# A change to a kernel

A Trainium2 kernel in raw Bass. Each change is traced through the code before it is run; then its result is given, and at the end why.

## The inputs

From the reference program:

~~~python
kernel_name = 'mk_xattn_ffn_d2_seqx_r8_88d656'
~~~

The reference program's inputs, by name, type and shape:

~~~text
x: float32 [8, 128, 128]
ctx_1024: float32 [8, 128, 128]
L0_xattn_Wq: float32 [128, 128]
L0_xattn_Wk: float32 [128, 128]
L0_xattn_Wv: float32 [128, 128]
L0_xattn_gate: float32 [1, 16, 1, 1]
L0_xattn_ln_g: float32 [128]
L0_xattn_ln_b: float32 [128]
L0_xattn_Wp: float32 [128, 128]
L0_xattn_bp: float32 [128]
L0_ffn_router_weight: float32 [16, 128]
L0_ffn_router_bias: float32 [16]
L0_ffn_gate_up_proj: float32 [16, 128, 256]
L0_ffn_gate_up_bias: float32 [16, 256]
L0_ffn_down_proj: float32 [16, 128, 128]
L0_ffn_down_bias: float32 [16, 128]
L1_xattn_Wq: float32 [128, 128]
L1_xattn_Wk: float32 [128, 128]
L1_xattn_Wv: float32 [128, 128]
L1_xattn_Wo: float32 [128, 128]
L1_ffn_gate_w: float32 [128, 8]
L1_ffn_base_wgu: float32 [128, 704]
L1_ffn_base_wd: float32 [352, 128]
L1_ffn_exp_wgu: float32 [8, 128, 704]
L1_ffn_exp_wd: float32 [8, 352, 128]
~~~

## The kernel

This version passes the check below. Parts that the changes do not touch are left out, as marked.

~~~python
from contextlib import ExitStack
import concourse.bass as bass
import numpy as np
from concourse import mybir
F32 = mybir.dt.float32
F32R = mybir.dt.float32r
BF16 = mybir.dt.bfloat16
ALU = mybir.AluOpType
ACT = mybir.ActivationFunctionType
AX_X = mybir.AxisListType.X
P = 128
B = 8
D = 128
H = 16
HD = D // H
GH = 4
G = H // GH
SLOT = P // GH
HB = 4
HALVES = B // HB
HT = HB * P
T = B * P
KEYS = 2 * P
LN_EPS = 1e-5
SCALE = float(HD) ** -0.5
E0, TOP0 = 16, 4
F0 = 128
ALPHA, LIMIT = 1.702, 7.0
E1, TOP1 = 8, 2
F1 = 352
CH1 = [(0, 128), (128, 128), (256, 96)]
# ... lines 32 to 39 stand in the diff
W_WIDTH = {"wv0": D, "wp0": D, "wv1": D, "rw0": E0, "gw1": E1}
W_AT, _at = {}, 0
for _n in W_NAMES:
    W_AT[_n] = _at
    _at += W_WIDTH[_n]
W_LN = _at
W_WO = _at + 2
W_END = W_WO + G * D
R_GATE, R_BP, R_RB, R_END = 0, H, H + D, H + D + E0
def two_layers(nc, x, ctx_t, qk_w, small_w, consts, rows, down_bias, gu_bias, part_sel, ident_bf, experts0, experts1, out):
    with ExitStack() as ctx:
        def sb(name, shape, dt=F32):
            return ctx.enter_context(nc.sbuf_tensor(name, shape, dt))
        def sem(name):
            return ctx.enter_context(nc.semaphore(name))
        ps = ctx.enter_context(nc.psum_tensor("ps", [P, 8, 512], F32))
        resid = sb("resid", [P, B, D])
        ctx_sb = sb("ctx_sb", [P, T])
        qk_hi = sb("qk_hi", [P, 4, G * P], F32R)
        qk_lo = sb("qk_lo", [P, 4, G * P], F32R)
        small = sb("small", [P, W_END])
        cst = sb("cst", [P, C_END])
        row = sb("row", [1, R_END])
# ... lines 63 to 69 stand in the diff
        idb = sb("idb", [P, P], BF16)
        xn = sb("xn", [P, B, D])
        stats = sb("stats", [P, B, 6])
        mv = sb("mv", [P, B, 3])
        rvar = sb("rvar", [P, B])
        rstd = sb("rstd", [P, B])
        x_f = sb("x_f", [P, T])
        x_hi = sb("x_hi", [P, T], F32R)
        x_lo = sb("x_lo", [P, T], F32R)
        c_f = sb("c_f", [P, HT])
        c_hi = sb("c_hi", [P, HT], F32R)
        c_lo = sb("c_lo", [P, HT], F32R)
        vals = sb("vals", [P, 2, HB, H, SLOT])
# ... lines 83 to 89 stand in the diff
        shift = sb("shift", [P, SH, GH, P], F32R)
        rsum = sb("rsum", [P, HB, H])
# ... lines 92 to 100 stand in the diff
        score = [sb(f"score{k}", [P, B, E0 + 8]) for k in range(2)]
        kept = sb("kept", [P, B, E0 + 8])
        tokw = sb("tokw", [P, B, E0])
        tokr = sb("tokr", [P, 2, B, E0])
        wparts = sb("wparts", [P, B, P], BF16)
        wt_bf = sb("wt_bf", [P, T], BF16)
        exp_f = sb("exp_f", [P, 2, 2 * F1])
        exp_d = sb("exp_d", [P, 2, 3 * D])
        exp_hi = sb("exp_hi", [P, 2, 2 * F1], F32R)
# ... lines 110 to 122 stand in the diff
        wt_f = room[:, 5, :]
        glu1 = room[:, 1:3, :].rearrange("p a (s n) -> p (a s) n", s=2)
        acc_sb = x_f
        ident = cst[:, C_ID:C_ID + P]
        qsel, ksel = cst[:, C_QSEL:C_QSEL + 1], cst[:, C_KSEL:C_KSEL + 1]
# ... lines 128 to 131 left out
        wo1 = small[:, W_WO:W_END].rearrange("p (g n) -> p g n", g=G)
        def sems(prefix, names):
            return {n: sem(prefix + n) for n in names.split()}
        loaded = sem("loaded")
        stored = sem("stored")
# ... lines 137 to 144 stand in the diff
            even, odd = stats[:, 0:n, 1:3], stats[:, 0:n, 4:6]
            for b in range(n):
                chain.step(dve.bn_stats(stats[:, b, :], src(b)))
            chain.sync()
            chain.step(dve.tensor_tensor(mv[:, 0:n, 0:2], even, odd, ALU.add))
            chain.step(dve.tensor_tensor(mv[:, 0:n, 2], even[:, :, 0], odd[:, :, 0], ALU.subtract))
            chain.sync()
            chain.step(dve.tensor_scalar(mv[:, 0:n, 1], mv[:, 0:n, 1], 1.0 / D, LN_EPS, ALU.mult, ALU.add))
            chain.step(dve.scalar_tensor_tensor(mv[:, 0:n, 2], mv[:, 0:n, 2], 0.25, mv[:, 0:n, 2], ALU.mult,
                                                ALU.mult))
            chain.step(dve.tensor_scalar(mv[:, 0:n, 0], mv[:, 0:n, 0], 0.5, None, ALU.mult))
            chain.sync()
            chain.step(dve.tensor_tensor(rvar[:, 0:n], mv[:, 0:n, 1], mv[:, 0:n, 2], ALU.add))
            chain.sync()
            dve.reciprocal(rvar[:, 0:n], rvar[:, 0:n]).then_inc(s[var], 1)
        class Chain:
            def __init__(self, eng, counter, base=0, per=None):
                self.eng, self.counter, self.base, self.per, self.n = eng, counter, base, per, 0
            def step(self, ins):
                self.n += 1
                ins.then_inc(self.counter, 1)
            def sync(self):
                self.eng.wait_ge(self.counter, self.base + self.n)
            def close(self):
                assert self.n == self.per, (self.n, self.per)
        block = ctx.enter_context(nc.Block())
# ... lines 171 to 176 stand in the diff
                sp.dma_start(exp_f[:, slot, 0:width], src[:, 0:width]).then_inc(ffn[k][f"wdma{slot}"], 16)
            if what != "gate_up":
                sp.dma_start(exp_d[:, slot, 0:d_width],
                             src[:, width:width + d_width]).then_inc(ffn[k][f"ddma{slot}"], 16)
        @block.sync
        def _(sp):
            for dst, src in ((resid[:], x.rearrange("b t d -> t b d")), (cst[:], consts), (qk_f, qk_w),
                             (ctx_sb[:], ctx_t), (small[:], small_w), (row[:], rows), (db0[:], down_bias), (biases[:], gu_bias),
                             (psel[:], part_sel), (idb[:], ident_bf)):
                sp.dma_start(dst, src).then_inc(loaded, 16)
            for e in range(2):
                fetch_expert(sp, 0, experts0[e], e)
            def block_queries(s, stk0, per_group):
                for g in range(G):
                    sp.wait_ge(s["stk"], stk0 + per_group * g + 1)
                    for j in range(GH):
                        rows_j = slice(SLOT * j, SLOT * (j + 1))
                        sp.dma_start(q_blk[rows_j, g, j, :].bitcast(F32),
                                     q_st[rows_j, g % 2, :].bitcast(F32)).then_inc(s[f"blk{g % 2}"], 16)
            def fetch_experts(k, experts, n):
                s = ffn[k]
                def gate_up(e, slot, src):
                    sp.wait_ge(s["wlo"], e - 1)
                    fetch_expert(sp, k, src, slot, "gate_up")
                def down(e, slot, src):
                    sp.wait_ge(s["wfree"], e - 1)
# ... lines 203 to 216 left out
            sp.wait_ge(ready["zeroed"], 1)
            with sp.Fori(0, HALVES) as i:
                block_queries(a0, i * (3 * G), 3)
# ... lines 220 to 227 stand in the diff
                    fetch_expert(sp, 1, experts1[e], e)
                fetch_experts(1, experts1, E1 + 1)
            last = [a0["res"], ffn[0]["res"], a1["res"], ffn[1]["res"]][STAGES - 1]
            per = [1, 1, 4, 1][STAGES - 1]
            for h in range(2):
                sp.wait_ge(last, per * (h + 1))
                sp.dma_start(out.rearrange("b t d -> t b d")[:, HB * h:HB * (h + 1), :],
                             resid[:, HB * h:HB * (h + 1), :]).then_inc(stored, 16)
            sp.wait_ge(stored, 32)
        LOADED = 16 * 10
        @block.gpsimd
        def _(pool):
# ... lines 240 to 243 left out
            pool.memset(vals[:], 0.0).then_inc(ready["ones"], 1)
            pool.wait_ge(ready["ones"], 2)
            pool.memset(vals[:, :, :, :, HD:HD + 1], 1.0).then_inc(ready["ones"], 1)
# ... lines 247 to 253 left out
            pool.memset(q_blk[:].bitcast(F32), 0.0).then_inc(ready["zeroed"], 1)
            pool.wait_ge(loaded, LOADED)
            with pool.Fori(0, HALVES) as i:
                for n in range(G * HB):
                    pool.wait_ge(a0["max"], i * 32 + 2 * n + 2)
                    if n >= SH:
                        pool.wait_ge(a0["st"], i * 32 + 2 * (n - SH + 1))
                    pool.tensor_tensor(shift[:, n % SH], ident.unsqueeze(1).to_broadcast([P, GH, P]),
                                       neg_max[:, n % SH, :].unsqueeze(2).to_broadcast([P, GH, P]),
                                       ALU.mult).then_inc(a0["shift"], 1)
            def low_parts(s, e, slot, width):
                pool.wait_ge(s["whi"], e + 1)
                pool.tensor_tensor(exp_lo[:, slot, 0:width], exp_f[:, slot, 0:width],
                                   exp_hi[:, slot, 0:width].bitcast(F32), ALU.subtract).then_inc(s["wlo"], 1)
            def weigh(s, n, e, h, unit, at):
                pool.wait_ge(s["glu"], n + 1)
                pool.wait_ge(s["wbc"], e * 2 + h + 1)
                pool.tensor_tensor(unit, unit, wbc[0:unit.shape[0], at, :], ALU.mult).then_inc(s["glw"], 1)
            if STAGES > 1:
# ... lines 273 to 280 left out
                with pool.Fori(0, E0 // 2 - 1) as i:
                    for slot in range(2):
                        expert0(i * 2 + slot, slot, False)
# ... lines 284 to 306 stand in the diff
                    low_parts(s, e, e, 2 * F1)
                def expert1(e, slot, last):
                    for h in range(2):
# ... lines 310 to 314 left out
                with pool.Fori(0, E1 // 2 - 1) as i:
# ... lines 316 to 320 left out
        def _(act):
            def copy(dst, src):
                return act.activation(dst, src, ACT.Copy)
            act.wait_ge(loaded, LOADED)
            act.activation(tanh_gate[:], row[:, R_GATE:R_GATE + H], ACT.Tanh).then_inc(ready["tanh"], 1)
            copy(negid[:], cst[:, C_NEG:C_NEG + P])
            copy(qk_hi[:], qk_f).then_inc(ready["qk_hi"], 1)
            def prelude(s, i, k):
                act.wait_ge(s["var"], i * k + 1)
                act.activation(rstd[:, 0:HB], rvar[:, 0:HB], ACT.Sqrt).then_inc(s["std"], 1)
                copy(c_f[:], ctx_sb[:, bass.ds(i * HT, HT)]).then_inc(s["ctxc"], 1)
                copy(c_hi[:], ctx_sb[:, bass.ds(i * HT, HT)]).then_inc(s["ctxc"], 1)
                act.wait_ge(s["xt"], i + 1)
                copy(x_f[:, 0:HT], ps[:, 0, :]).then_inc(s["xc"], 1)
                copy(x_hi[:, 0:HT], ps[:, 0, :]).then_inc(s["xc"], 1)
            def copy_values(s, base, c):
# ... lines 337 to 347 stand in the diff
                for c in range(2):
                    copy_values(s, i * 2, c)
                act.wait_ge(s["firstp"], i + 1)
                copy(first_b[:], ps[:, 3, :].rearrange("p (b d) -> p b d", b=HB)).then_inc(s["firstb"], 1)
                for n in range(3):
                    round_piece(s, i * 12, n)
                for n in range(G * HB):
                    g, b = divmod(n, HB)
                    for c in range(2):
                        act.wait_ge(s["st"], i * 32 + 2 * n + c + 1)
                        if n >= 2:
                            act.wait_ge(s["pv"], i * 16 + n - 1)
                        act.activation(probs[:, n % 2, c, :], ps[:, 4 + c, :], ACT.Exp,
                                       scale=SCALE).then_inc(s["exp"], 1)
                    for piece in pieces_at(n):
                        round_piece(s, i * 12, piece)
                    if g >= 1 and b == 1:
                        act.wait_ge(s["pv"], i * 16 + 4 * g)
                        copy(heads_t[:, g - 1, :], ps[:, 6 + (g - 1) % 2, :]).then_inc(s["ot"], 1)
                act.wait_ge(s["pv"], i * 16 + 16)
                copy(heads_t[:, G - 1, :], ps[:, 6 + (G - 1) % 2, :]).then_inc(s["ot"], 1)
                act.wait_ge(s["var2"], i + 1)
                act.activation(rstd[:, 0:HB], rvar[:, 0:HB], ACT.Sqrt).then_inc(s["std2"], 1)
                act.wait_ge(s["t2"], i + 1)
                act.activation(ln_t, ps[:, 6, :], ACT.Identity, bias=ln_b, scale=ln_g).then_inc(s["aff"], 1)
            def ffn_prelude(s, k):
                width = 2 * (F0, F1)[k]
                for e in range(2):
                    act.wait_ge(s[f"wdma{e}"], 16)
                    copy(exp_hi[:, e, 0:width], exp_f[:, e, 0:width]).then_inc(s["whi"], 1)
                act.wait_ge(s["var"], 1)
                act.activation(rstd[:], rvar[:], ACT.Sqrt).then_inc(s["std"], 1)
                act.wait_ge(s["xt"], 1)
                both = ps[:, 0:2, :].rearrange("p k n -> p (k n)")
                copy(x_f[:], both).then_inc(s["xc"], 1)
                copy(x_hi[:], both).then_inc(s["xc"], 1)
                act.wait_ge(s["lmax"], 1)
                e = (E0, E1)[k]
                act.activation(logit[:, :, 0:e], logit[:, :, 0:e], ACT.Exp).then_inc(s["e"], 1)
                act.wait_ge(s["wt"], 1)
                both = ps[:, 3:5, :].rearrange("p k n -> p (k n)")
                copy(wt_bf[:], both).then_inc(s["wtc"], 1)
                if k == 0:
                    copy(wt_f[:], both).then_inc(s["wtc"], 1)
            def high_parts(s, i, slot, k, units):
# ... lines 393 to 395 left out
                copy(exp_hi[:, slot, 0:width], exp_f[:, slot, 0:width]).then_inc(s["whi"], 1)
            def weights_copy(s, e, h, at):
                act.wait_ge(s["wb"], e * 2 + h + 1)
                copy(wbc[:, at, :], ps[:, 4 + h, :]).then_inc(s["wbc"], 1)
            def acc_copy(s):
                for h in range(2):
                    act.wait_ge(s["down"], h + 1)
                    copy(acc_sb[:, 512 * h:512 * (h + 1)], ps[:, 6 + h, :]).then_inc(s["acc"], 1)
            if STAGES > 1:
# ... lines 405 to 416 left out
                with act.Fori(0, E0 // 2 - 1) as i:
                    for slot in range(2):
                        expert0(i, slot, False)
                for slot in range(2):
                    expert0(E0 // 2 - 1, slot, True)
# ... lines 422 to 444 stand in the diff
                def silu(e, slot, h, c, m):
                    n = h * 3 + c
                    act.wait_ge(s["gu"], (e * 6 + n) * 2 + 1)
# ... lines 448 to 467 left out
        def _(dve):
            dve.wait_ge(loaded, LOADED)
            dve.wait_ge(ready["qk_hi"], 1)
            dve.tensor_tensor(qk_lo[:], qk_f, qk_hi[:].bitcast(F32), ALU.subtract).then_inc(ready["split"], 1)
            dve.tensor_scalar(up_b[:], biases[:, 1, :], 1.0, None, ALU.add)
            def normalised(s, chain, src, n, std, std_at, done):
                dve.wait_ge(s[std], std_at)
                for b in range(n):
                    dve.tensor_scalar(xn[:, b, :], src(b), mv[:, b, 0:1], rstd[:, b:b + 1], ALU.subtract,
                                      ALU.mult).then_inc(s[done], 1)
            def split_half(s, i):
                dve.wait_ge(s["ctxc"], i * 2 + 2)
                dve.tensor_tensor(c_lo[:], c_f[:], c_hi[:].bitcast(F32), ALU.subtract).then_inc(s["lo"], 1)
                dve.wait_ge(s["xc"], i * 2 + 2)
                dve.tensor_tensor(x_lo[:, 0:HT], x_f[:, 0:HT], x_hi[:, 0:HT].bitcast(F32),
                                  ALU.subtract).then_inc(s["lo"], 1)
            def stack_piece(s, base, per_group, n, blk, skip_first):
                g, kind = divmod(n, per_group)
                dve.wait_ge(s["rnd"], base + n + 1)
                src, hi = ps[:, n % 2, :], rnd[:, n % 2, :].bitcast(F32)
                if kind == 0:
                    if g >= 2:
                        dve.wait_ge(s[f"blk{g % 2}"], blk + 16 * GH * (g // 2))
                    dve.scalar_tensor_tensor(q_st[:, g % 2, :], hi, qsel, src, ALU.mult,
                                             ALU.add).then_inc(s["stk"], 1)
                else:
                    lead = 1 if skip_first and kind == 1 else 0
                    at = (kind - 1) * P
                    dve.scalar_tensor_tensor(
                        k_st[:, g, :, at + lead:at + P],
                        hi.rearrange("p (b k) -> p b k", b=HB)[:, :, lead:], ksel,
                        src.rearrange("p (b k) -> p b k", b=HB)[:, :, lead:], ALU.mult,
                        ALU.add).then_inc(s["stk"], 1)
            with dve.Fori(0, HALVES) as i:
                s = a0
                chain = Chain(dve, s["chain"], i * A0_CHAIN, A0_CHAIN)
                def tile_of_half(b):
                    return resid[:, bass.ds(i * HB + b, 1), :].rearrange("p o d -> p (o d)")
                layer_norm_stats(dve, s, tile_of_half, HB, chain, "var")
                normalised(s, chain, tile_of_half, HB, "std", i + 1, "norm")
# ... lines 508 to 542 left out
                half = resid[:, bass.ds(i * HB, HB), :]
# ... lines 544 to 547 left out
            def ffn_prelude(s, k):
# ... lines 549 to 554 left out
                dve.tensor_tensor(x_lo[:], x_f[:], x_hi[:].bitcast(F32), ALU.subtract).then_inc(s["lo"], 1)
# ... lines 556 to 589 left out
                for part in range(PARTS):
                    cols = wparts[:, :, E0 * part:E0 * part + e]
# ... lines 592 to 600 left out
            def ffn_residual(s):
                for h in range(2):
                    dve.wait_ge(s["tr"], h + 1)
                    half = resid[:, HB * h:HB * (h + 1), :]
                    dve.tensor_tensor(half, half, ps[:, h, :].rearrange("p (b d) -> p b d", b=HB),
                                      ALU.add).then_inc(s["res"], 1)
                dve.wait_ge(s["res"], 2)
            if STAGES > 1:
                s = ffn[0]
                ffn_prelude(s, 0)
                def clamp0(e, h, first=False):
                    at = bass.ds(e, 1)
# ... lines 613 to 620 left out
                def activate0(e, slot, h):
                    dve.wait_ge(s["glw"], e * 2 + h + 1)
                    dve.wait_ge(s["ua"], e * 2 + h + 1)
                    dve.scalar_tensor_tensor(act_f[:, 2 * slot + h, :], up_a[:, h, :], 1.0 - LIMIT,
                                             gate_a[:, h, :], ALU.max, ALU.mult).then_inc(s["act"], 1)
# ... lines 626 to 632 left out
                with dve.Fori(0, E0 // 2 - 1) as i:
                    for slot in range(2):
                        expert0(i * 2 + slot, slot, False)
                for slot in range(2):
# ... lines 637 to 673 stand in the diff
                def activate1(e, slot, h, c, m, routed):
                    n = h * 3 + c
                    at = (6 * slot + n) % 4
                    dve.wait_ge(s["gu"], (e * 6 + n) * 2 + 2)
                    dve.wait_ge(s["glw" if routed else "glu"], e * 6 + n + 1)
                    dve.tensor_tensor(act_f[0:m, at, :], glu1[0:m, at, :], ps[0:m, 2 + n % 2, :],
                                      ALU.mult).then_inc(s["act"], 1)
# ... lines 681 to 690 left out
        def _(pe):
            def mm(dst, lhs, rhs, start=True, stop=True):
                return pe.matmul(dst, lhs, rhs, start=start, stop=stop, skip_group_check=True)
            def three_pass(dst, lhs_hi, lhs_lo, rhs_hi, rhs_lo):
                mm(dst, lhs_hi, rhs_hi, True, False)
                mm(dst, lhs_hi, rhs_lo, False, False)
                return mm(dst, lhs_lo, rhs_hi, False, True)
# ... lines 698 to 700 left out
            def turn(s, count, base, src, n, bank, done):
                for b in range(n):
                    pe.wait_ge(s[count], base + b + 1)
                    ins = pe.transpose(ps[:, bank + b // 4, (b % 4) * P:(b % 4 + 1) * P], src[:, b, :], ident)
                ins.then_inc(s[done], 1)
            def values(s, wv, c, src):
                for b in range(HB):
                    ins = mm(ps[:, 1 + c, b * P:(b + 1) * P], src[:, b * P:(b + 1) * P], wv)
                ins.then_inc(s["v"], 1)
            def project_piece(s, layer, base, per_group, n):
                g, kind = divmod(n, per_group)
                if n >= 2:
                    pe.wait_ge(s["stk"], base + n - 1)
                which, hi, lo = (0, x_hi[:, 0:HT], x_lo[:, 0:HT]) if kind == 0 else \
                    (1, c_hi[:], c_lo[:]) if kind == 1 else (1, x_hi[:, 0:HT], x_lo[:, 0:HT])
                cols = slice(g * P, (g + 1) * P)
                three_pass(ps[:, n % 2, :], qk_hi[:, 2 * layer + which, cols], qk_lo[:, 2 * layer + which, cols],
                           hi, lo).then_inc(s["proj"], 1)
            with pe.Fori(0, HALVES) as i:
# ... lines 720 to 756 left out
                def weigh_values(n):
# ... lines 758 to 760 left out
                    for c in range(2):
                        pe.wait_ge(s["exp"], i * 32 + 2 * n + c + 1)
# ... lines 763 to 766 left out
                    ins.then_inc(s["pv"], 1)
# ... lines 768 to 779 left out
                pe.wait_ge(s["ot"], i * G + G)
# ... lines 781 to 792 left out
            def ffn_prelude(s, k):
                e = (E0, E1)[k]
                turn(s, "norm", 0, xn, B, 0, "xt")
                pe.wait_ge(s["xc"], 2)
                for t in range(B):
                    dst = ps[:, 2, t * e:(t + 1) * e]
                    ins = mm(dst, x_f[:, t * P:(t + 1) * P], w[("rw0", "gw1")[k]], True, k == 1)
                    if k == 0:
                        ins = mm(dst, one_row, row[:, R_RB:R_RB + e], False, True)
                ins.then_inc(s["logit"], 1)
                pe.wait_ge(s["wp"], 1)
                for t in range(B):
                    ins = mm(ps[:, 3 + t // 4, (t % 4) * P:(t % 4 + 1) * P], wparts[:, t, :], idb[:])
                ins.then_inc(s["wt"], 1)
                pe.wait_ge(s["wtc"], 2 - k)
                for h in range(2):
# ... lines 809 to 815 stand in the diff
                tokens = slice(h * 512, (h + 1) * 512)
                for at, b0, read in ((gate, 0, gate_read), (up, 2, up_read)):
                    if read is not None:
                        pe.wait_ge(*read)
                    cols = slice(at, at + m)
                    three_pass(ps[0:m, b0 + bank, :], hi[:, slot, cols], lo[:, slot, cols], x_hi[:, tokens],
                               x_lo[:, tokens]).then_inc(s["gu"], 1)
            def spread_weights(s, e, h):
                mm(ps[:, 4 + h, :], psel[:, bass.ds(e, 1), :].rearrange("p o m -> p (o m)"),
# ... lines 825 to 832 left out
            if STAGES > 1:
# ... lines 834 to 860 left out
                with pe.Fori(0, E0 // 2 - 1) as i:
                    for slot in range(2):
                        expert0(i, slot, False)
                for slot in range(2):
# ... lines 865 to 914 stand in the diff
                def gates1(e, slot, n, first=False):
                    h, c = divmod(n, 3)
                    at, m = CH1[c]
# ... lines 918 to 920 left out
                    gate_up(s, slot, at, F1 + at, m, h, n % 2, *reads)
                def down1(e, i, slot, n, final):
                    h, c = divmod(n, 3)
# ... lines 924 to 959 left out
def kernel(**inputs):
# ... lines 961 to 989 left out
    wo = np.zeros((GH, SLOT, G, D), f32)
# ... lines 991 to 1015 left out
~~~

## The check

Each version is built for the chip and then run in the instruction-level simulator with its race detector on. The run must end, and the outputs must be finite and agree with the reference within bounds. A version can fail by a data race, a semaphore race, a deadlock, NaN or inf, wrong values, a read of memory that it has not written, or a refusal by the build. The simulator fills memory that was never written with NaN and refuses most reads of bytes that still belong to an earlier tile.

## Change 1, to the kernel above

~~~diff
--- before.py
+++ after.py
@@ -32,8 +32,11 @@
 PARTS = 3
 OUTW = D + H
 SH = 3
+UQ = P // 2
+UNITS = B * P // UQ
+POOL_HEADS = 4
 STAGES = 4
-A0_CHAIN, A1_CHAIN = 24, 10
+A0_CHAIN = 24
 C_ID, C_NEG, C_QSEL, C_KSEL, C_ONE, C_GATHER = 0, 128, 256, 257, 258, 258 + P
 C_END = C_GATHER + G * OUTW
 W_NAMES = ["wv0", "wp0", "wv1", "rw0", "gw1"]
@@ -63,7 +66,7 @@
         negid = sb("negid", [P, P], F32R)
         ones = sb("ones", [P, P], F32R)
         ones_but0 = sb("ones_but0", [P, P], F32R)
-        zero_r = sb("zero_r", [P, 512], F32R)
+        zero_r = sb("zero_r", [P, P], F32R)
         tanh_gate = sb("tanh_gate", [1, H])
         db0 = sb("db0", [P, D])
         psel = sb("psel", [P, E0, P], BF16)
@@ -83,7 +86,7 @@
         first_v = sb("first_v", [1, HB, H, HD])
         first_b = sb("first_b", [P, HB, D])
         rnd = sb("rnd", [P, 2, 512], F32R)
-        q_st = sb("q_st", [P, 2, HT], F32R)
+        q_st = sb("q_st", [P, G, HT], F32R)
         q_blk = sb("q_blk", [P, G, GH, HT], F32R)
         k_st = sb("k_st", [P, G, HB, KEYS], F32R)
         neg_max = sb("neg_max", [P, SH, GH])
@@ -92,9 +95,9 @@
         attn = sb("attn", [P, HB, H, HD])
         attn_bf = sb("attn_bf", [P, HB, D], BF16)
         ln_t = attn[:].rearrange("p b h d -> p (b h d)")
-        hmax = sb("hmax", [P, 2, P], F32R)
-        hrec = sb("hrec", [P, 2, P])
-        heads1 = sb("heads1", [P, 2, G, P])
+        hmax = sb("hmax", [P, 2, UQ], F32R)
+        hrec = sb("hrec", [P, 2, UQ])
+        heads1 = sb("heads1", [P, G, P])
         logit = sb("logit", [P, B, E0])
         top8 = sb("top8", [P, B, 8])
         rmax = sb("rmax", [P, B])
@@ -110,13 +113,14 @@
         exp_lo = sb("exp_lo", [P, 2, 2 * F1], F32R)
         biases = sb("biases", [P, 2, E0])
         up_b = sb("up_b", [P, E0])
+        k1 = k_st[:].rearrange("p g b k -> p g (b k)")
         room = sb("room", [P, 6, 1024])
         flat = room[:].rearrange("p a n -> p (a n)")
         qk_f = flat[:, 0:2048].rearrange("p (w n) -> p w n", w=4)
         probs = flat[:, 0:2048].rearrange("p (s c n) -> p s c n", s=2, c=2)
         heads_t = flat[:, 2048:4096].rearrange("p (g n) -> p g n", g=G)
-        hprobs = flat[:, 0:4096].rearrange("p (s h q) -> p s h q", s=2, h=H)
-        hsum = flat[:, 4096:6144].rearrange("p (s h q) -> p s h q", s=2, h=H // 2)
+        hprobs = flat[:, 0:3072].rearrange("p (s h q) -> p s h q", s=3, h=H)
+        hsum = flat[:, 3072:4096].rearrange("p (s h q) -> p s h q", s=2, h=H // 2)
         gate_a, up_a = (room[:, n, :].rearrange("p (s n) -> p s n", s=2) for n in (2, 5))
         wbc = room[:, 0:2, :].rearrange("p a (s n) -> p (a s) n", s=2)
         act_f = room[:, 3:5, :].rearrange("p a (s n) -> p (a s) n", s=2)
@@ -137,8 +141,8 @@
         ready = sems("ready_", "zeroed ones tanh split qk_hi")
         a0 = sems("a0_", "var std norm xt ctxc xc lo v vcopy first firstp firstb proj rnd stk blk0 blk1 qk max shift st "
                          "exp pv ot gat attn var2 std2 norm2 t2 aff wp res chain")
-        a1 = sems("a1_", "var std norm xt ctxc xc lo v vcopy proj rnd stk blk0 blk1 st max nm exp sum rec wts pv ot wo "
-                         "res chain pchain")
+        a1 = sems("a1_", "var std norm xt xc xlo ctxc clo v vcopy proj rnd stk blk0 blk1 blk2 blk3 st max nm exp pairs sum "
+                         "rec wtd wtp pv ot wo res chain")
         ffn = [sems(f"f{k}_", "var std norm xt xc lo logit lmax e tokw wp wt wtc wdma0 wdma1 ddma0 ddma1 wfree whi wlo gu wb wbc "
                               "ga ua glu glw act down acc tr res chain") for k in range(2)]
         def layer_norm_stats(dve, s, src, n, chain, var):
@@ -171,6 +175,7 @@
         def pieces_at(n):
             g, b = divmod(n, HB)
             return [] if g + 1 == G or b > 1 else [3 * (g + 1) + 2] if b else [3 * (g + 1), 3 * (g + 1) + 1]
+        PIECES1 = [(what, half, g) for what, half in (("k", 1), ("q", 0), ("k", 0), ("q", 1)) for g in range(G)]
         def fetch_expert(sp, k, src, slot, what="both"):
             width, d_width = ((2 * F0, D), (2 * F1, 3 * D))[k]
             if what != "down":
@@ -220,8 +225,15 @@
             if STAGES > 1:
                 fetch_experts(0, experts0, E0)
             if STAGES > 2:
-                with sp.Fori(0, HALVES) as i:
-                    block_queries(a1, i * (2 * G), 2)
+                for b in range(B):
+                    sp.wait_ge(a1["stk"], (2 if b < HB else 4) * G)
+                    if b >= HB:
+                        sp.wait_ge(a1["st"], 2 * (b - HB) + 2)
+                    cols = slice((b % HB) * P, (b % HB + 1) * P)
+                    for j in range(GH):
+                        rows_j = slice(SLOT * j, SLOT * (j + 1))
+                        sp.dma_start(q_blk[rows_j, :, j, cols].bitcast(F32),
+                                     q_st[rows_j, :, cols].bitcast(F32)).then_inc(a1[f"blk{b % HB}"], 16)
             if STAGES > 3:
                 for e in range(2):
                     sp.wait_ge(ffn[0]["down"], 2)
@@ -284,23 +296,21 @@
                 for slot in range(2):
                     expert0(E0 - 2 + slot, slot, True)
             if STAGES > 2:
-                with pool.Fori(0, HALVES) as i:
-                    chain = Chain(pool, a1["pchain"], i * (3 * HB), 3 * HB)
-                    for b in range(HB):
-                        pool.wait_ge(a1["exp"], i * HB + b + 1)
-                        if b >= 2:
-                            pool.wait_ge(a1["rec"], i * HB + b - 1)
-                        chain.step(pool.tensor_tensor(hsum[:, b % 2], hprobs[:, b % 2, 0:8, :],
-                                                      hprobs[:, b % 2, 8:16, :], ALU.add))
-                        for k in (4, 2, 1):
-                            chain.sync()
-                            ins = pool.tensor_tensor(hsum[:, b % 2, 0:k, :], hsum[:, b % 2, 0:k, :],
-                                                     hsum[:, b % 2, k:2 * k, :], ALU.add)
-                            if k > 1:
-                                chain.step(ins)
-                            else:
-                                ins.then_inc(a1["sum"], 1)
-                    chain.close()
+                s = a1
+                def pair_sums(u):
+                    pool.wait_ge(s["exp"], u + 1)
+                    if u >= 2:
+                        pool.wait_ge(s["sum"], u - 1)
+                    pool.tensor_tensor(hsum[:, u % 2], hprobs[:, u % 3, 0:H // 2, :], hprobs[:, u % 3, H // 2:H, :],
+                                       ALU.add).then_inc(s["pairs"], 1)
+                pair_sums(0)
+                for u in range(UNITS):
+                    if u + 1 < UNITS:
+                        pair_sums(u + 1)
+                    pool.wait_ge(s["rec"], u + 1)
+                    mine = hprobs[:, u % 3, H - POOL_HEADS:H, :]
+                    pool.tensor_tensor(mine, mine, hrec[:, u % 2, :].unsqueeze(1).to_broadcast([P, POOL_HEADS, UQ]),
+                                       ALU.mult).then_inc(s["wtp"], 1)
             if STAGES > 3:
                 s = ffn[1]
                 for e in range(2):
@@ -337,11 +347,11 @@
                 act.wait_ge(s["v"], base + c + 1)
                 copy(vals[:, c, :, :, 0:HD], ps[:, 1 + c, :].rearrange("p (b h d) -> p b h d", b=HB, h=H)
                      ).then_inc(s["vcopy"], 1)
-            def round_piece(s, base, n):
+            def round_piece(s, base, n, bank=0):
                 act.wait_ge(s["proj"], base + n + 1)
                 if n >= 2:
                     act.wait_ge(s["stk"], base + n - 1)
-                copy(rnd[:, n % 2, :], ps[:, n % 2, :]).then_inc(s["rnd"], 1)
+                copy(rnd[:, n % 2, :], ps[:, bank + n % 2, :]).then_inc(s["rnd"], 1)
             with act.Fori(0, HALVES) as i:
                 s = a0
                 prelude(s, i, 1)
@@ -422,23 +432,42 @@
                 acc_copy(s)
             if STAGES > 2:
                 s = a1
-                with act.Fori(0, HALVES) as i:
-                    prelude(s, i, 1)
-                    copy_values(s, i, 0)
-                    for n in range(2 * G):
-                        round_piece(s, i * (2 * G), n)
-                    for b in range(HB):
-                        act.wait_ge(s["nm"], i * HB + b + 1)
-                        act.activation(hprobs[:, b % 2].rearrange("p h q -> p (h q)"),
-                                       ps[:, 4 * (b % 2):4 * (b % 2) + 4, :].rearrange("p k n -> p (k n)"),
-                                       ACT.Exp, scale=SCALE).then_inc(s["exp"], 1)
-                        if b >= 1:
-                            act.wait_ge(s["pv"], i * HB + b)
-                            copy(heads1[:, (b - 1) % 2].rearrange("p g q -> p (g q)"),
-                                 ps[:, 4 * ((b - 1) % 2), :]).then_inc(s["ot"], 1)
-                    act.wait_ge(s["pv"], i * HB + HB)
-                    copy(heads1[:, (HB - 1) % 2].rearrange("p g q -> p (g q)"),
-                         ps[:, 4 * ((HB - 1) % 2), :]).then_inc(s["ot"], 1)
+                def exponentials(u):
+                    act.wait_ge(s["nm"], u + 1)
+                    if u >= 3:
+                        act.wait_ge(s["pv"], u - 2)
+                    act.activation(hprobs[:, u % 3].rearrange("p h q -> p (h q)"),
+                                   ps[:, 2 * (u % 3):2 * (u % 3) + 2, :].rearrange("p k n -> p (k n)"),
+                                   ACT.Exp, scale=SCALE).then_inc(s["exp"], 1)
+                def weighted_values(b):
+                    act.wait_ge(s["pv"], 2 * b + 2)
+                    if b:
+                        act.wait_ge(s["wo"], b)
+                    copy(heads1[:].rearrange("p g q -> p (g q)"), ps[:, 7, :]).then_inc(s["ot"], 1)
+                for half in range(HALVES):
+                    act.wait_ge(s["v"], half + 1)
+                    copy(vals[:, half, :, :, 0:HD], ps[:, 4 + half, :].rearrange("p (b h d) -> p b h d", b=HB, h=H)
+                         ).then_inc(s["vcopy"], 1)
+                act.wait_ge(s["var"], 1)
+                act.activation(rstd[:], rvar[:], ACT.Sqrt).then_inc(s["std"], 1)
+                for n in range(G):
+                    round_piece(s, 0, n, 6)
+                act.wait_ge(s["proj"], G)
+                copy(c_hi[:], ctx_sb[:, 0:HT]).then_inc(s["ctxc"], 1)
+                act.wait_ge(s["xt"], 1)
+                for half in range(HALVES):
+                    copy(x_hi[:, half * HT:(half + 1) * HT], ps[:, 2 + half, :]).then_inc(s["xc"], 1)
+                for n in range(G, 3 * G + 2):
+                    round_piece(s, 0, n, 6)
+                exponentials(0)
+                for n in range(3 * G + 2, 4 * G):
+                    round_piece(s, 0, n, 6)
+                for u in range(UNITS):
+                    if u + 1 < UNITS:
+                        exponentials(u + 1)
+                    if u >= 2 and u % 2 == 0:
+                        weighted_values(u // 2 - 1)
+                weighted_values(B - 1)
             if STAGES > 3:
                 s = ffn[1]
                 ffn_prelude(s, 1)
@@ -637,37 +666,62 @@
                     expert0(E0 - 2 + slot, slot, slot == 1)
                 ffn_residual(s)
             if STAGES > 2:
-                with dve.Fori(0, HALVES) as i:
-                    s = a1
-                    chain = Chain(dve, s["chain"], i * A1_CHAIN, A1_CHAIN)
-                    def tile_of_half(b):
-                        return resid[:, bass.ds(i * HB + b, 1), :].rearrange("p o d -> p (o d)")
-                    layer_norm_stats(dve, s, tile_of_half, HB, chain, "var")
-                    normalised(s, chain, tile_of_half, HB, "std", i + 1, "norm")
-                    split_half(s, i)
-                    for n in range(2 * G):
-                        stack_piece(s, i * (2 * G), 2, n, i * 128, False)
-                    by_head = ps[:].rearrange("p k (j q) -> p q (k j)", j=GH)
-                    def head_max(b):
-                        dve.wait_ge(s["st"], i * HB + b + 1)
-                        dve.tensor_reduce(hmax[:, b % 2, :], by_head[:, :, H * (b % 2):H * (b % 2) + H], AX_X,
-                                          ALU.max).then_inc(s["max"], 1)
-                    head_max(0)
-                    head_max(1)
-                    for b in range(HB):
-                        dve.wait_ge(s["sum"], i * HB + b + 1)
-                        dve.reciprocal(hrec[:, b % 2, :], hsum[:, b % 2, 0, :]).then_inc(s["rec"], 1)
-                        dve.wait_ge(s["rec"], i * HB + b + 1)
-                        dve.tensor_tensor(hprobs[:, b % 2], hprobs[:, b % 2],
-                                          hrec[:, b % 2, :].unsqueeze(1).to_broadcast([P, H, P]),
-                                          ALU.mult).then_inc(s["wts"], 1)
-                        dve.wait_ge(s["wo"], i * HB + b + 1)
-                        tile = tile_of_half(b)
-                        dve.tensor_tensor(tile, tile, ps[:, 4 * (b % 2) + 1, 0:D], ALU.add).then_inc(s["res"], 1)
-                        if b + 2 < HB:
-                            head_max(b + 2)
-                    dve.wait_ge(s["res"], i * HB + HB)
-                    chain.close()
+                s = a1
+                chain = Chain(dve, s["chain"])
+                def stack1(n):
+                    what, half, g = PIECES1[n]
+                    dve.wait_ge(s["rnd"], n + 1)
+                    if what == "q" and half == 1 and g == 0:
+                        for b in range(HB):
+                            dve.wait_ge(s[f"blk{b}"], 16 * GH)
+                    dst, sel = (q_st[:, g, :], qsel) if what == "q" else (k1[:, g, half * HT:(half + 1) * HT], ksel)
+                    dve.scalar_tensor_tensor(dst, rnd[:, n % 2, :].bitcast(F32), sel, ps[:, 6 + n % 2, :], ALU.mult,
+                                             ALU.add).then_inc(s["stk"], 1)
+                def head_max(u):
+                    dve.wait_ge(s["st"], u + 1)
+                    if u >= 2:
+                        dve.wait_ge(s["nm"], u - 1)
+                    scores = ps[:, 2 * (u % 3):2 * (u % 3) + 2, :].rearrange("p k (a q) -> p q (k a)", q=UQ)
+                    dve.tensor_reduce(hmax[:, u % 2, :], scores, AX_X, ALU.max).then_inc(s["max"], 1)
+                def add_batch(b):
+                    dve.wait_ge(s["wo"], b + 1)
+                    dve.tensor_tensor(resid[:, b, :], resid[:, b, :], ps[:, 6, 0:D], ALU.add).then_inc(s["res"], 1)
+                layer_norm_stats(dve, s, lambda b: resid[:, b, :], B, chain, "var")
+                for n in range(2):
+                    stack1(n)
+                normalised(s, chain, lambda b: resid[:, b, :], B, "std", 1, "norm")
+                for n in range(2, G):
+                    stack1(n)
+                dve.wait_ge(s["ctxc"], 1)
+                dve.tensor_tensor(c_lo[:], ctx_sb[:, 0:HT], c_hi[:].bitcast(F32), ALU.subtract).then_inc(s["clo"], 1)
+                for half in range(HALVES):
+                    dve.wait_ge(s["xc"], half + 1)
+                    cols = slice(half * HT, (half + 1) * HT)
+                    dve.tensor_tensor(x_lo[:, cols], ps[:, 2 + half, :], x_hi[:, cols].bitcast(F32),
+                                      ALU.subtract).then_inc(s["xlo"], 1)
+                for n in range(G, 3 * G):
+                    stack1(n)
+                head_max(0)
+                stack1(3 * G)
+                head_max(1)
+                for n in range(3 * G + 1, 4 * G):
+                    stack1(n)
+                for u in range(UNITS):
+                    if u + 2 < UNITS:
+                        head_max(u + 2)
+                    dve.wait_ge(s["sum"], u + 1)
+                    if u >= 2:
+                        dve.wait_ge(s["wtp"], u - 1)
+                    dve.reciprocal(hrec[:, u % 2, :], ps[:, 2 * (u % 3), 0:UQ]).then_inc(s["rec"], 1)
+                    dve.wait_ge(s["rec"], u + 1)
+                    mine = hprobs[:, u % 3, 0:H - POOL_HEADS, :]
+                    dve.tensor_tensor(mine, mine,
+                                      hrec[:, u % 2, :].unsqueeze(1).to_broadcast([P, H - POOL_HEADS, UQ]),
+                                      ALU.mult).then_inc(s["wtd"], 1)
+                    if u >= 3 and u % 2 == 1:
+                        add_batch((u - 3) // 2)
+                add_batch(B - 1)
+                dve.wait_ge(s["res"], B)
             if STAGES > 3:
                 s = ffn[1]
                 ffn_prelude(s, 1)
@@ -809,7 +863,7 @@
                     if k == 0:
                         mm(ps[:, 6 + h, :], db0[:], wt_f[:, h * 512:(h + 1) * 512], True, False)
                     else:
-                        mm(ps[:, 6 + h, :], zero_r[:, 0:P], zero_r[:], True, False)
+                        mm(ps[:, 6 + h, :], zero_r[:], x_hi[:, 0:512], True, False)
                 pe.wait_ge(s["lo"], 1)
             def gate_up(s, slot, gate, up, m, h, bank, gate_read=None, up_read=None):
                 hi, lo = exp_hi, exp_lo
@@ -865,50 +919,100 @@
                     expert0(E0 // 2 - 1, slot, slot == 1)
                 ffn_end(s)
             if STAGES > 2:
-                with pe.Fori(0, HALVES) as i:
-                    s = a1
-                    turn(s, "norm", i * HB, xn, HB, 0, "xt")
-                    pe.wait_ge(s["ctxc"], i * 2 + 2)
-                    values(s, w["wv1"], 0, c_f)
-                    pe.wait_ge(s["vcopy"], i + 1)
-                    pe.wait_ge(s["lo"], i * 2 + 2)
-                    for n in range(2 * G):
-                        project_piece(s, 1, i * (2 * G), 2, n)
-                    def head_scores(b):
-                        if b >= 2:
-                            pe.wait_ge(s["res"], i * HB + b - 1)
-                        for g in range(G):
-                            if b == 0:
-                                pe.wait_ge(s[f"blk{g % 2}"], i * 128 + 64 * (g // 2 + 1))
-                            ins = mm(ps[:, 4 * (b % 2) + g, :].rearrange("p (j q) -> p j q", j=GH),
-                                     k_st[:, g, b, 0:P], q_blk[:, g, :, b * P:(b + 1) * P], True, False)
-                        ins.then_inc(s["st"], 1)
-                    def less_max(b):
-                        pe.wait_ge(s["max"], i * HB + b + 1)
-                        for g in range(G):
-                            ins = mm(ps[:, 4 * (b % 2) + g, :].rearrange("p (j q) -> p j q", j=GH), negid[:],
-                                     hmax[:, b % 2, :].unsqueeze(1).to_broadcast([P, GH, P]), False, True)
-                        ins.then_inc(s["nm"], 1)
-                    pe.wait_ge(s["stk"], i * (2 * G) + 2 * G)
-                    head_scores(0)
-                    head_scores(1)
-                    less_max(0)
-                    less_max(1)
+                s = a1
+                def project1(n):
+                    what, half, g = PIECES1[n]
+                    if n >= 2:
+                        pe.wait_ge(s["stk"], n - 1)
+                    if what == "k":
+                        which, hi, lo = 3, c_hi[:], c_lo[:]
+                        if half == 0 and g == 0:
+                            pe.wait_ge(s["clo"], 1)
+                    else:
+                        cols = slice(half * HT, (half + 1) * HT)
+                        which, hi, lo = 2, x_hi[:, cols], x_lo[:, cols]
+                        if g == 0:
+                            pe.wait_ge(s["xlo"], half + 1)
+                    cols = slice(g * P, (g + 1) * P)
+                    three_pass(ps[:, 6 + n % 2, :], qk_hi[:, which, cols], qk_lo[:, which, cols],
+                               hi, lo).then_inc(s["proj"], 1)
+                def head_scores(u):
+                    b, r = divmod(u, 2)
+                    if u == 0:
+                        pe.wait_ge(s["stk"], 3 * G)
+                        pe.wait_ge(s["xlo"], 2)
+                    if r == 0:
+                        pe.wait_ge(s[f"blk{b % HB}"], 16 * GH * (b // HB + 1))
+                    if u >= 3:
+                        pe.wait_ge(s["rec"], u - 2)
+                    at = (b % HB) * P + r * UQ
+                    for g in range(G):
+                        ins = mm(ps[:, 2 * (u % 3) + g // 2, (g % 2) * GH * UQ:(g % 2 + 1) * GH * UQ
+                                    ].rearrange("p (j q) -> p j q", j=GH),
+                                 k1[:, g, b * P:(b + 1) * P], q_blk[:, g, :, at:at + UQ], g % 2 == 0, False)
+                    ins.then_inc(s["st"], 1)
+                def less_max(u):
+                    pe.wait_ge(s["max"], u + 1)
+                    for k in range(2):
+                        ins = mm(ps[:, 2 * (u % 3) + k, :].rearrange("p (a q) -> p a q", q=UQ), negid[:],
+                                 hmax[:, u % 2, :].unsqueeze(1).to_broadcast([P, H // 2, UQ]), False, True)
+                    ins.then_inc(s["nm"], 1)
+                def head_sum(u):
+                    pe.wait_ge(s["pairs"], u + 1)
+                    for h in range(H // 2):
+                        ins = mm(ps[:, 2 * (u % 3), 0:UQ], ident, hsum[:, u % 2, h, :], h == 0, h == H // 2 - 1)
+                    ins.then_inc(s["sum"], 1)
+                def weigh_values1(u):
+                    b, r = divmod(u, 2)
+                    if u == 0:
+                        pe.wait_ge(s["stk"], 4 * G)
+                        pe.wait_ge(s["vcopy"], 2)
+                    elif r == 0:
+                        pe.wait_ge(s["ot"], b)
+                    pe.wait_ge(s["wtd"], u + 1)
+                    pe.wait_ge(s["wtp"], u + 1)
+                    for g in range(G):
+                        for j in range(GH):
+                            ins = mm(ps[SLOT * j:SLOT * (j + 1), 7, g * P + r * UQ:g * P + (r + 1) * UQ],
+                                     vals[:, b // HB, b % HB, GH * g + j, :], hprobs[:, u % 3, GH * g + j, :])
+                    ins.then_inc(s["pv"], 1)
+                def project_out(b):
+                    pe.wait_ge(s["ot"], b + 1)
+                    if b:
+                        pe.wait_ge(s["res"], b)
+                    for g in range(G):
+                        ins = mm(ps[:, 6, 0:D], heads1[:, g, :], wo1[:, g, :], g == 0, g == G - 1)
+                    ins.then_inc(s["wo"], 1)
+                for half in range(HALVES):
                     for b in range(HB):
-                        pe.wait_ge(s["wts"], i * HB + b + 1)
-                        for g in range(G):
-                            for j in range(GH):
-                                ins = mm(ps[SLOT * j:SLOT * (j + 1), 4 * (b % 2), g * P:(g + 1) * P],
-                                         vals[:, 0, b, GH * g + j, :], hprobs[:, b % 2, GH * g + j, :])
-                        ins.then_inc(s["pv"], 1)
-                        pe.wait_ge(s["ot"], i * HB + b + 1)
-                        for g in range(G):
-                            ins = mm(ps[:, 4 * (b % 2) + 1, 0:D], heads1[:, b % 2, g, :], wo1[:, g, :],
-                                     g == 0, g == G - 1)
-                        ins.then_inc(s["wo"], 1)
-                        if b + 2 < HB:
-                            head_scores(b + 2)
-                            less_max(b + 2)
+                        at = (half * HB + b) * P
+                        ins = mm(ps[:, 4 + half, b * P:(b + 1) * P], ctx_sb[:, at:at + P], w["wv1"])
+                    ins.then_inc(s["v"], 1)
+                for n in range(G):
+                    project1(n)
+                turn(s, "norm", 0, xn, B, 2, "xt")
+                for n in range(G, 3 * G):
+                    project1(n)
+                pe.wait_ge(s["vcopy"], 2)
+                head_scores(0)
+                head_scores(1)
+                for n in (12, 13):
+                    project1(n)
+                less_max(0)
+                for n in (14, 15):
+                    project1(n)
+                for u in range(UNITS):
+                    if u + 2 < UNITS:
+                        head_scores(u + 2)
+                    if u + 1 < UNITS:
+                        less_max(u + 1)
+                    if u >= 3 and u % 2 == 1:
+                        project_out((u - 3) // 2)
+                    head_sum(u)
+                    if u >= 1:
+                        weigh_values1(u - 1)
+                weigh_values1(UNITS - 1)
+                project_out(B - 1)
             if STAGES > 3:
                 s = ffn[1]
                 ffn_prelude(s, 1)
~~~

### Trace

1. Hunks in order.
- Constants: UQ=64, UNITS=16, POOL_HEADS=4. A1_CHAIN is dropped.
- Buffers: `zero_r` shrinks to [P,P], `q_st` grows to G slots, `hmax`/`hrec` become half width, `heads1` has one slot. `k1` is a view of `k_st`. `hprobs` is flat 0:3072 in 3 slots, `hsum` flat 3072:4096 in 2 slots.
- a1 semaphores gain xlo, clo, blk2, blk3, pairs, wtd, wtp. `PIECES1` is added.
- SP: eight rounds of four DMAs replace the loop.
- Pool: pair sums, plus scaling of heads 12..15.
- Act: `round_piece` takes a bank; the a1 body is unrolled.
- DVE: a1 unrolled over 16 units.
- PE: ffn[1] zero seed uses `x_hi`; a1 unrolled, scores in banks 0-5, output projection in bank 6, weighted values in bank 7.

2. Space and views. `q_st` adds 4096 bytes per partition; `zero_r` gives back 1536, `hmax` 512, `hrec` 512, `heads1` 2048. The sum shrinks by 512. 3*16*64=3072 and 2*8*64=1024, so the views fit without overlap. The a1 list has 31 names; with 34 in a0 and about 32 in each ffn, the semaphores stay below the 256 on the core, of which some are reserved.

3. Is the zero seed safe? `mm(ps[:, 6 + h, :], zero_r[:], x_hi[:, 0:512], True, False)` follows `pe.wait_ge(s["xc"], 2)`, and the second xc increment is the full `x_hi` copy. The operand is finite, so the product is 0 over 512 columns. Both operands are F32R. The `zero_r` memset and any a0 use of it are in left-out lines.

4. First key pieces use old data: which half? Pieces 0..3 are ("k",1,g) and read `c_hi`, `c_lo` before a1 writes them. The last a0 trip, i=1, put context half 1 there, and the printed ffn code does not write them, so half 1 is right. Act refills `c_hi` after `act.wait_ge(s["proj"], G)`. DVE rewrites `c_lo` after ctxc 1, and PE waits clo 1 at piece 8. The weight indexes 3 and 2 equal the old 2*1+which.

5. Prologue order. PE writes values to banks 4,5, then pieces 0,1 to banks 6,7. Act copies the values, waits var, writes std, then rounds 0. DVE does statistics (var), stack 0,1, normalise, stack 2,3. Piece 2 waits stk 1. The turn waits norm up to 8 and fills banks 2,3. Act copies `x_hi` per half; DVE subtracts from bank 2+half after xc half+1, with one PSUM input. While DVE reads bank 2, Act may read bank 3, a different bank. Piece 4 waits xlo 1, piece 12 waits xlo 2. The `ffn_end` waits are left out; the Act order of weight copies before `acc_copy` covers banks 4,5 if acc is waited there, as transposing the accumulator needs.

6. Rounding pipeline: proj n+1, Act copy, rnd n+1, DVE reads the same bank and `rnd`, stk. PE piece n and Act copy n both require stk n-1, so the piece two earlier has finished with its bank and slot. No two engines meet in bank 6 or 7.

7. Query blocks. For b=0..3 SP waits stk 8, meaning pieces 0..7, and copies 32 rows of [4,128] into the diagonal rows; the zeros elsewhere stay. Each blk reaches 64. DVE waits all four at 64 before piece 12 overwrites `q_st`. Batch 4 waits stk 16 and st 2, after units 0,1 read those `q_blk` columns. PE waits 128 at unit 8. Could a second round fill a wait for 64? It needs stk 16, which DVE reaches only after its 64 waits, and st 2(b-4)+2, which follows the PE wait for batch b-4. Both 64 and 128 are full totals.

8. Scores. Unit u uses banks 2*(u%3), +1. For g even start=True clears the bank bits and writes columns 0:256; g odd has start False and finds clear bits in 256:512, so it overwrites. The Trainium skill's PSUM page states this idiom for disjoint columns. `less_max` then adds over 512 set columns. The (k a) merge has strides 512 and 64 with a=8, so it flattens to 16 heads in order 4g+j. Operands are F32R.

9. Start of the units. Unit 0 waits stk 12 and xlo 2, and PE waited vcopy 2, so banks 0-5 are free. PE: scores 0,1, pieces 12,13, less_max 0, pieces 14,15. DVE: head_max 0, stack 12, head_max 1, stack 13-15. Act rounds to 13, exp 0, then rounds 14,15. Is there a cycle? Piece 14 needs stk 13, which is stack 12; stack 13 needs rnd 14, issued before exp 0; exp 0 needs nm 1, which needs max 1 only. It advances.

10. Middle trip u=5. PE scores 7 waits rec 5, so unit 4, the last user of banks 2,3, is past its reciprocal. less_max 6 waits max 7, done in DVE trip 4. project_out(1) waits ot 2 and res 1: Act trip 4 issues weighted_values(1) after pv 4, and PE did weigh 3 in trip 4. head_sum 5 waits pairs 6, issued by Pool in its trip 4. weigh 4 waits wtd 5, wtp 5, and ot 2 for bank 7. DVE head_max 7 waits st 8 and nm 6, then sum 6, later wo 2, all issued earlier by PE. No engine waits on its own later work.

11. Shared buffers.
- `hprobs[u%3]`: exp u waits pv u-2, so weigh u-3 is finished.
- `hsum[u%2]`: pair u waits sum u-1, so head_sum u-2 is finished.
- `hrec[u%2]`: the reciprocal waits wtp u-1. DVE's own read of u-2 is covered because head_sum u comes after weigh u-2, which waited wtd.
- DVE scales heads 0:12 and Pool 12:16, disjoint, both after rec u+1, and the pair reads are finished because sum follows pairs.
- `hmax[u%2]`: head_max waits nm u-1.

12. Does head_sum collide with the exponential in the same bank? It waits pairs u+1, which waited exp u+1, so Act has finished. The reciprocal reads after sum, and scores u+3 wait rec u+1. Eight identity products accumulate hsum 0..7, which gives the sum over 16 heads. Pool touches only SBUF.

13. Bank 7: each start=True product clears bits but not data; nothing accumulates between them, so r=0 columns survive r=1. `heads1` is rewritten after wo b, and bank 6 after res b. Pieces 14,15 are off banks 6,7 because weigh 0 waits stk 16 before project_out(0).

14. Last trips. u=15: project_out(6), head_sum 15, weigh 14; then weigh 15, project_out(7). Act's last loop copy is batch 6 at u=14, then batch 7 on pv 16 and wo 7. DVE adds 6 at u=15, then 7, then waits res 8. ffn[1] statistics thus read a complete `resid`, and its turn into banks 0,1 waits norm, after the last reciprocal. `room` reuse by Act follows pv 16.

15. Weighing: no fault was met. The riskiest new access is head_sum writing into the score bank of its own unit, closed by `pe.wait_ge(s["pairs"], u + 1)` before and `pe.wait_ge(s["rec"], u - 2)` for the next owner. What remains uncertain is left-out lines that use `zero_r` or end ffn[0]. The forecast is a pass.

Verdict before the run: it passes the check (chance of passing: 85 in 100).

### Result

The version passed the check.

## Why change 1 passed

A near version failed with a data race:

~~~text
PsumBankConflict: PSUM bank conflict (core 0): PE WRITE(ps) and the earlier DVE READ(ps) both use PSUM bank 0, partitions 0-31, and nothing orders them: the earlier instruction is DVE instruction #315 and engine PE is only synchronized with DVE instructions through #314.
Prior Instruction I-1971 : DVE TensorTensor wait:S[f0_tr]>=1 out=[dt.float32@resid_set:[[1024, 128], [1, 512]]] in=[dt.float32@resid_set:[[1024, 128], [1, 512]], dt.float32@ps_set:[[4096, 128], [1, 512]]] op=AluOpType.add  update:S[f0_res]++1
[cut]
~~~

From that version to this one:

~~~diff
--- before.py
+++ after.py
@@ -447,5 +447,5 @@
                 for half in range(HALVES):
                     act.wait_ge(s["v"], half + 1)
-                    copy(vals[:, half, :, :, 0:HD], ps[:, half, :].rearrange("p (b h d) -> p b h d", b=HB, h=H)
+                    copy(vals[:, half, :, :, 0:HD], ps[:, 4 + half, :].rearrange("p (b h d) -> p b h d", b=HB, h=H)
                          ).then_inc(s["vcopy"], 1)
                 act.wait_ge(s["var"], 1)
@@ -987,5 +987,5 @@
                     for b in range(HB):
                         at = (half * HB + b) * P
-                        ins = mm(ps[:, half, b * P:(b + 1) * P], ctx_sb[:, at:at + P], w["wv1"])
+                        ins = mm(ps[:, 4 + half, b * P:(b + 1) * P], ctx_sb[:, at:at + P], w["wv1"])
                     ins.then_inc(s["v"], 1)
                 for n in range(G):
~~~

The easiest place to break is the hand-over from ffn[0] to the unrolled a1. The last DVE work of ffn[0] is `ffn_residual`, which reads `ps[:, h, :]`, banks 0 and 1, into `resid`. PE opens a1 with the value products, and no printed a1 wait stands before them.

The near version wrote them to `ps[:, half, ...]`. The message names the pair's DVE side: I-1971, waiting `S[f0_tr]>=1`, reads bank 0, DVE instruction #315, while PE is synchronized only through #314. The PE side is likely the first value product, since the PE line is cut and only these bank indices differ.

This version writes `ps[:, 4 + half, ...]`, and Act copies from the same banks, so the first PE writes miss the residual reads. Banks 0 and 1 are next written by `head_scores(0)`, after `pe.wait_ge(s["xlo"], 2)`. DVE raises `xlo` behind the residual additions and behind `dve.wait_ge(s["res"], 2)`. The earlier readers of banks 4 and 5 are Act's `wbc` copies; the PE waits that cover them are in left-out lines, and the pass supports them.

The deciding rule, one bank and quadrant for one engine at a time unless ordered, is in the message and on the Trainium skill's PSUM page, which reports a hardware error on trn2.

The trace in hindsight. The forecast was right. Step 5 came nearest: it put the values in banks 4,5 and covered them through the Act copies. It never named the DVE residual reads of banks 0 and 1, the hazard the near version met, so the real risk was only partly closed. Step 9's "banks 0-5 are free" holds, though for banks 0 and 1 the reason is DVE order behind `xlo`, which it did not give. Steps 3 and 5 rested on left-out lines, the `zero_r` memset and `ffn_end`; the pass settles both for the simulator only.

To carry over. When a phase's first PSUM writes are moved ahead of any wait, list which other engines read or wrote each target bank and quadrant in the preceding phase and find what orders the last access of each before the writes, or check that the bank is a different one.
